# A change to a kernel

A Trainium2 kernel in raw Bass. Each change is traced through the code before it is run; then its result is given, and at the end why.

## The inputs

The reference program's inputs, by name, type and shape:

~~~text
x: float32 [12500, 128]
src: int32 [200000]
dst: int32 [200000]
edge_weight: float32 [200000]
L0_gnn_W: float32 [1, 128]
L1_gnn_W_n: float32 [4, 128, 64]
L1_gnn_a_src: float32 [4, 64]
L1_gnn_a_dst: float32 [4, 64]
L1_gnn_mlp_W1: float32 [256, 256]
L1_gnn_mlp_b1: float32 [256]
L1_gnn_mlp_W2: float32 [256, 128]
L1_gnn_mlp_b2: float32 [128]
L2_gnn_W: float32 [128, 128]
L2_gnn_b: float32 [128]
L3_gnn_We1: float32 [257, 128]
L3_gnn_be1: float32 [128]
L3_gnn_We2: float32 [128, 128]
L3_gnn_be2: float32 [128]
L3_gnn_Wu1: float32 [256, 128]
L3_gnn_bu1: float32 [128]
L3_gnn_Wu2: float32 [128, 128]
L3_gnn_bu2: float32 [128]
L3_gnn_gamma: float32 [128]
L3_gnn_beta: float32 [128]
~~~

## The kernel

This version passes the check below. Parts that the changes do not touch are left out, as marked.

~~~python
from contextlib import ExitStack
import concourse.bass as bass
from concourse import mybir
F32 = mybir.dt.float32
BF16 = mybir.dt.bfloat16
I32 = mybir.dt.int32
U8 = mybir.dt.uint8
ALU = mybir.AluOpType
ACT = mybir.ActivationFunctionType
AX = mybir.AxisListType
P = 128
N = 12500
F = 128
E = 200000
H = 4
DH = 64
NT = -(-N // P)
NP = NT * P
NLAST = N - (NT - 1) * P
NB = 16
EB = NB * P
B = -(-E // EB)
ELAST = E - (B - 1) * EB
PAD_NODE = NP - 1
RANKS = N + 4 * P + 4
TILES = -(-E // P)
GR = -(-TILES // 4)
SIZE = [min(4, TILES - 4 * g) for g in range(GR)]
QB, BASE, REL = 64, 32, 0
# ... lines 30 to 36 stand in the diff
FETCHED0 = [NB * b + NB - 1 for b in range(9, 90, APART)]
W0, W1, XR = F + 1, H * DH + H + 1, F + 8
GX = 18
assert B <= P and ELAST % P == 64
def one_hot(eng, out, iota, index, weight=None):
    if weight is None:
        return eng.tensor_scalar(out, iota, index, None, ALU.is_equal)
    return eng.tensor_scalar(out, iota, index, weight, ALU.is_equal, ALU.mult)
def prog(nc, a, out, stop=99, debug=False):
    kind = "ExternalOutput" if debug else "Internal"
    def dram(name, shape, dt):
        return nc.dram_tensor(name, shape, dt, kind=kind).ap()
    wcol_d = dram("wcol_d", (P, B * NB), F32)
    pen_d = dram("pen_d", (B * NB, P + 1), F32)
    rowpen_d = dram("rowpen_d", (2, B, NB), F32)
    lrrow_d = dram("lrrow_d", (B, EB), U8)
    base_d = dram("base_d", (B, NB), I32)
# ... lines 54 to 62 left out
    far_d = dram("far_d", (sum(map(len, FETCHED)), P), I32)
    lrn_d = dram("lrn_d", (NT, P), BF16)
    with ExitStack() as top:
        def sb(name, shape, dt=F32, ctx=top):
            return ctx.enter_context(nc.sbuf_tensor(name, shape, dt))
        iota = sb("iota", [P, P])
        iotap = sb("iotap", [P, 1])
        ident = sb("ident", [P, P])
        ones = sb("ones", [P, P])
        eps = sb("eps", [P, 1])
        gout, dinv, dn = sb("gout", [P, NT], I32), sb("dinv", [P, NT]), sb("dn", [P, NT, 2])
        idx = sb("idx", [P, B, NB])
        lr = sb("lr", [P, B, NB], BF16)
        regs = sb("regs", [P, B * NB], I32)
        s_far = [top.enter_context(nc.semaphore(f"s_far{i}")) for i in range(DEEP)]
        first = top.enter_context(ExitStack())
        lrf = sb("lrf", [P, B, NB], F32, first)
        wn, vs = sb("wn", [P, H, DH], F32, first), sb("vs", [P, 2 * H], F32, first)
        wb = sb("wb", [P, F], F32, first)
        num = dict(grank=sb("grank", [P, NT], I32, first), gnode=sb("gnode", [P, NT], I32, first), degn=sb("degn", [P, NT], F32, first),
# ... lines 83 to 91 stand in the diff
        with ExitStack() as ctx:
            acc = sb("acc0", [P, 1, RANKS], F32, ctx)
            with nc.psum_tensor("hist", [NT, P], F32) as hist:
                with ExitStack() as ring:
                    rows = sb("rows0", [P, 32, 4, W0], F32, ring)
                    tables = dict(wcol=wcol_d, pen=pen_d, rowpen=rowpen_d, lrrow=lrrow_d, base=base_d, rel=rel_d, qbase=qbase_d,
                                  t0=t0_d, bd=bd_d, xp=xp_d)
                    prepare(nc, sb, acc, rows, wn, vs, consts, a, tables)
                    if stop <= 0:
                        return
                    for i, n in enumerate((16, 16, 16, 16, 8)):
                        consts["landed"][i] += 16 * n
                    edge_soft(nc, sb, 1, t0_d, acc, hist, dict(consts, rows=rows, src=a["src"]), d)
                    for i, n in enumerate((32, 32, 20, 20, 19)):
                        consts["landed"][i + 3] += 16 * n
                    for k in range(len(FETCHED0)):
                        consts["far"][k % DEEP] += 16 * P
# ... lines 109 to 112 left out
                node0(nc, sb, acc, wn, vs, consts, a, d)
# ... lines 114 to 117 left out
        edge_soft(nc, sb, H, t1_d, big, None, dict(consts, dn=dn, dinv=dinv, gout=gout), d)
# ... lines 119 to 122 left out
        node1(nc, sb, big, dn, dinv, gout, consts, a, d)
# ... lines 124 to 127 left out
        consts["flist"] = sb("flist", [33, max(map(len, FETCHED)) * P], I32)
        edge_light(nc, sb, "sum", t2_d, big, dict(consts, dn=dn, w=w, a=a), d)
        node2(nc, sb, big, dinv, w, consts, a, d)
        if stop <= 5:
            return
        edge_light(nc, sb, "mlp", t3_d, big, dict(consts, bet=w["bet"], crow=a["L3_gnn_We1"][2 * F:2 * F + 1, :]), dict(d, dst=bd_d))
        node3(nc, sb, big, gout, w, consts, a, d, out)
def prepare(nc, sb, acc, rows, wn, vs, c, a, d):
    ident, iota, iotap, ones, idx, lr, regs, lrf, hi, lo, wb = (
        c[n] for n in ("ident", "iota", "iotap", "ones", "idx", "lr", "regs", "lrf", "hi", "lo", "wb"))
# ... lines 138 to 141 left out
    with ExitStack() as ctx:
        def s(name, shape, dt=F32):
            return sb(name, shape, dt, ctx)
        def sem(name):
            return ctx.enter_context(nc.semaphore(name))
# ... lines 147 to 165 left out
        ti = [ctx.enter_context(nc.psum_tensor(f"ti{i}", [P, 4, P], F32)) for i in range(2)]
        tp = [ctx.enter_context(nc.psum_tensor(f"tp{i}", [P, 4, P], F32)) for i in range(2)]
        offp = ctx.enter_context(nc.psum_tensor("offp", [P, 1], F32))
        pv = ctx.enter_context(nc.psum_tensor("pv", [P, 2 * H], F32))
        side = ctx.enter_context(nc.psum_tensor("side", [P, 512], F32))
        wbp, zp, c0 = side[:, 0:F], side[0:B, F:F + 1], side[0:B, F + 1:F + 1 + NB]
        s_iota, s_made, s_idx, s_off, s_tp, s_ev = (sem(n) for n in ("s_iota", "s_made", "s_idx", "s_off", "s_tp", "s_ev"))
        s_src, s_dst, s_w = c["s_in"]
# ... lines 174 to 176 left out
        block = ctx.enter_context(nc.Block(no_gpsimd_drain=True))
# ... lines 178 to 193 left out
        def _(e):
            e.iota(ii[:, :], [[1, P]], base=0, channel_multiplier=0).then_inc(s_iota, 1)
            e.iota(ip[:, :], [[1, 1]], base=0, channel_multiplier=1).then_inc(s_iota, 1)
            for g in range(GX):
                b16, q = divmod(g, QT)
                e.wait_ge(s_idx, q + 1)
                for j in range(4):
                    t = 4 * q + j
                    e.indirect_dma_start(rows[:, g, j, 0:F], None, a["x"],
                                         bass.IndirectOffsetOnAxis(ap=idx[:, b16, t:t + 1].bitcast(I32), axis=0)
                                         ).then_inc(c["s_g"][g // 4], 16)
# ... lines 205 to 271 left out
        def _(e):
            e.wait_ge(s_made, CONST)
            e.wait_ge(s_made, SRCF)
            for q in range(QT):
                if q >= 2:
                    e.wait_ge(s_idx, q - 1)
                for j in range(4):
                    t = 4 * q + j
                    last = e.transpose(ti[q % 2][:, j, 0:B], srcf[:, t * P:(t + 1) * P], ident[0:B, 0:B])
# ... lines 281 to 288 left out
            for k in range(4 * QT):
# ... lines 290 to 298 left out
                for j in range(4):
                    t = 4 * q + j
                    last = e.transpose(tp[k % 2][:, j, 0:B], (wrow, hif, lof, rel)[m][:, t * P:(t + 1) * P], ident[0:B, 0:B])
                last.then_inc(s_tp, 1)
        @block.vector
        def _(e):
# ... lines 305 to 313 left out
            e.tensor_copy(iota[:, :], ii[:, :])
            e.tensor_copy(iotap[:, :], ip[:, :])
            e.memset(ones[:, :], 1.0)
            e.memset(c["eps"][:, :], 1e-5)
            e.drain()
            one_hot(e, ident[:, :], iota[:, :], iotap[:, 0:1])
            e.tensor_scalar(tri[:, :], iota[:, :], iotap[:, 0:1], None, ALU.is_gt)
# ... lines 321 to 384 left out
                e.memset(x[:, B - 1, ELAST // P + 1:NB], 200.0)
            e.drain()
            e.tensor_copy(lr[:, :, :], lrf[:, :, :])
            for q in range(4):
                e.wait_ge(c["s_g"][q], 16 * 16)
                score(flat[:, 16 * q:16 * q + 16, :], 16)
    for i, n in enumerate((3, 7, 3)):
        c["come"][i] += 16 * n
def dump(nc, src, dst):
    with nc.semaphore("s_dump" + dst.tensor.name) as s, nc.Block() as block:
        @block.sync
        def _(e):
            e.dma_start(dst, src).then_inc(s, 16)
            e.wait_ge(s, 16)
def load_values(nc, engine, ap, most):
    _, v = nc.values_load_multi_w_load_instructions(ap, engines=(engine,), min_val=0, max_val=most,
                                                    skip_runtime_bounds_check_because="no rank is above N")
# ... lines 402 to 408 stand in the diff
        def s(name, shape, dt=F32):
            return sb(f"{name}_{mode}", shape, dt, ctx)
        def ps(name, shape):
            return ctx.enter_context(nc.psum_tensor(f"{name}_{mode}", shape, F32))
        def sem(name):
            return ctx.enter_context(nc.semaphore(f"{name}_{mode}"))
        rows = s("rows", [P, NR, 4, F])
        idx, lr, regs = c["idx"], c["lr"], c["regs"]
        lanes = ([], FETCHED[1] if mlp else [])
        lane = {t: (q, k) for q, tiles in enumerate(lanes) for k, t in enumerate(tiles)}
# ... lines 419 to 425 stand in the diff
            crowb = s("crowb", [P, F])
            dw = s("dw", [P, ND, 4, F])
            ST = s("ST", [P, 2, 4, P])
            pre = [ps(f"pre{i}", [P, 4, P]) for i in range(2)]
            s_base = sem("s_base")
            s_edge = [sem(f"s_edge{i}") for i in range(NW)]
            s_dw = [sem(f"s_dw{i}") for i in range(ND)]
            s_st, s_ex, s_pre, s_gelu = sem("s_st"), sem("s_ex"), sem("s_pre"), sem("s_gelu")
        else:
            we2, we2T = s("we2", [P, F]), s("we2T", [P, F])
            be2, be9, betc, buc = s("be2", [P, 1]), s("be9", [P, 9]), s("betc", [P, 1]), s("buc", [P, 1])
            bu2, be3 = s("bu2", [3, F]), s("be3", [3, F])
            v9, v9r, v9p = s("v9", [9, F]), s("v9r", [9, F]), s("v9p", [9, 3, F], BF16)
            mask, degf, deg = s("mask", [9, 6]), s("degf", [NT, P]), s("deg", [NT, 3, P], BF16)
            pw = ps("pw", [P, 4, P])
            s_w, s_dd, s_p, s_pv = sem("s_w"), sem("s_dd"), sem("s_p"), sem("s_pv")
            many = [len(tiles) for tiles in FETCHED]
            fcol, fidx = s("fcol", [P, sum(many)]), s("fidx", [sum(many), P], I32)
            px = ps("px", [P, P])
            s_fx = sem("s_fx")
        flist = c["flist"]
        frow = [s(f"frow{q}", [P, DEEP, F]) for q in range(2)]
        s_far, before = [c["s_in"], c["s_far"]], [list(c["come"]), list(c["far"])]
        s_g, landed = c["s_g"], list(c["landed"])
        s_init, s_S, s_mm, s_add = sem("s_init"), sem("s_S"), sem("s_mm"), sem("s_add")
        block = ctx.enter_context(nc.Block(no_gpsimd_drain=True))
        def near(g):
            return sum(4 * g + j not in lane for j in range(SIZE[g]))
        byte = table.rearrange("n f -> (n f)").bitcast(U8).rearrange("(o x) -> o x", o=1)
        def rows_of(e, engine, q, k, p, n):
            r0 = load_values(nc, engine, flist[32 * q:32 * q + 1, k * P + p:k * P + p + n], N * F * 4)
            for i in range(n):
                e.dma_start(frow[q][p + i:p + i + 1, k % DEEP, :].bitcast(U8), byte[:, bass.ds(r0[i], F * 4)]
                            ).then_inc(s_far[q][k % DEEP], 16)
        def gathered(g):
            return s_g[g % NR], landed[g % NR] + 16 * sum(near(k) for k in range(g % NR, g + 1, NR))
        def windows(g):
            return s_dw[g % ND], 16 * sum(SIZE[k] for k in range(g % ND, g + 1, ND))
        @block.sync
        def _(e):
            if not mlp:
                a, wt = c["a"], c["w"]
                row = lambda n, k: a[n].rearrange("(o f) -> o f", o=1).broadcast_to([k, F])
                col = lambda n: a[n].rearrange("(p o) -> p o", o=1)
                e.dma_start(we2[:, :], a["L3_gnn_We2"]).then_inc(s_w, 16)
                e.dma_start(wt["wu"][:, :, :], a["L3_gnn_Wu1"].rearrange("(k p) j -> p k j", p=P)).then_inc(s_w, 16)
                e.dma_start(wt["we"][:, :, :], a["L3_gnn_We1"][0:2 * F, :].rearrange("(k p) j -> p k j", p=P)).then_inc(s_w, 16)
                e.dma_start(wt["wu2"][:, :], a["L3_gnn_Wu2"]).then_inc(s_w, 16)
                e.dma_start(wt["wg"][:, :], a["L2_gnn_W"]).then_inc(s_w, 16)
                e.dma_start(wt["bg"][:, :], row("L2_gnn_b", P)).then_inc(s_w, 16)
                for t, n in ((be2, "L3_gnn_be2"), (betc, "L3_gnn_beta"), (buc, "L3_gnn_bu1")):
                    e.dma_start(t[:, :], col(n), allow_slow_non_contiguous=True).then_inc(s_w, 16)
                for t, n, k in ((wt["be"], "L3_gnn_be1", P), (wt["bet"], "L3_gnn_beta", P), (wt["gam"], "L3_gnn_gamma", P),
                                (bu2, "L3_gnn_bu2", 3), (be3, "L3_gnn_beta", 3)):
                    e.dma_start(t[:, :], row(n, k)).then_inc(s_w, 16)
                e.wait_ge(s_fx, 3)
                e.dma_start(d["far"], fidx[:, :]).then_inc(s_dd, 16)
                e.wait_ge(s_dd, 16)
                for q in range(2):
                    if many[q]:
                        e.dma_start(flist[32 * q:32 * q + 1, 0:many[q] * P],
                                    d["far"][q * many[0]:q * many[0] + many[q], :].rearrange("t e -> (t e)").rearrange("(o x) -> o x", o=1)
                                    ).then_inc(s_dd, 16)
                listed = 16 + 16 * sum(n > 0 for n in many)
# ... lines 490 to 496 left out
            for g in range(GR):
                b, q = divmod(g, NQ)
                if q == 0:
                    if b >= NW:
                        e.wait_ge(s_ex, (b - NW + 1) * NQ)
                    e.dma_start(lrb[:, b % NW, :], d["lrrow"][b:b + 1, :].broadcast_to([P, EB])).then_inc(s_edge[b % NW], 16)
                    r0 = load_values(nc, SP, regs[BASE:BASE + 1, b * NB:(b + 1) * NB], N)
                if g >= ND:
                    e.wait_ge(s_ex, g - ND + 1)
                for j in range(SIZE[g]):
                    e.dma_start(dw[:, g % ND, j, :], d["dst"][bass.ds(r0[4 * q + j], P), :]).then_inc(s_dw[g % ND], 16)
        @block.gpsimd
        def _(e):
            for g in range(GR):
                if g >= NR:
                    e.wait_ge(s_mm, g - NR + 1)
                b, q = divmod(g, NQ)
                for j in range(SIZE[g]):
                    t = 4 * q + j
                    if 4 * g + j in lane:
                        continue
                    e.indirect_dma_start(rows[:, g % NR, j, :], None, table,
                                         bass.IndirectOffsetOnAxis(ap=idx[:, b, t:t + 1].bitcast(I32), axis=0)
                                         ).then_inc(s_g[g % NR], 16)
        if mlp:
            @block.scalar
            def _(e):
                for g in range(GR):
                    e.wait_ge(s_pre, g + 1)
                    v = rows[:, g % NR, 0:SIZE[g], :]
                    e.activation(v, v, ACT.Gelu).then_inc(s_gelu, 1)
                    k, step = divmod(g - (lanes[1][0] // 4 - 4 * APART), 4 * APART)
                    if 0 <= k < len(lanes[1]) and step * 6 < P:
                        rows_of(e, mybir.EngineType.Activation, 1, k, 6 * step, min(6, P - 6 * step))
        @block.tensor
        def _(e):
            e.wait_ge(s_init, 1)
            if not mlp:
                e.wait_ge(s_fx, 1)
                e.transpose(px[0:sum(many), :], fcol[:, :], c["ident"][:, :]).then_inc(s_fx, 1)
                wt = c["w"]
                e.wait_ge(s_w, 16 * 14)
                e.transpose(pw[:, 0, :], we2[:, :], c["ident"][:, :])
                e.transpose(pw[0:NT, 3, :], c["dn"][:, :, 0], c["ident"][:, :]).then_inc(s_p, 1)
                e.wait_ge(s_pv, 1)
                e.matmul(pw[:, 1, :], we2T[:, :], wt["wu"][:, 1, :], start=True, stop=True)
                e.matmul(pw[0:9, 2, :], be9[:, :], wt["wu"][:, 1, :], start=True, stop=True).then_inc(s_p, 1)
                e.wait_ge(s_pv, 2)
                e.matmul(pw[:, 0, 0:1], wt["wu"][:, 0, :], betc[:, :], start=True, stop=True).then_inc(s_p, 1)
            def expand(g):
                sw, nw = windows(g)
                e.wait_ge(sw, nw)
                if g >= 2:
                    e.wait_ge(s_pre, g - 1)
                e.wait_ge(s_st, g + 1)
                for j in range(SIZE[g]):
# ... lines 553 to 561 stand in the diff
                else:
                    sg, ng = gathered(g)
                    e.wait_ge(sg, ng)
                for j in range(SIZE[g]):
                    x = rows[:, g % NR, j, :]
                    if not mlp and 4 * g + j in lane:
# ... lines 568 to 574 stand in the diff
            if mlp:
                expand(0)
            for i in range(GR + lag):
                g = i - lag
                if mlp and i + 1 < GR:
                    expand(i + 1)
                if g < 0:
                    continue
                b, q = divmod(g, NQ)
                if q == 0:
                    r0 = load_values(nc, PE, regs[REL:REL + 1, b * NB:(b + 1) * NB], 3 * P)
                place(g, r0[4 * q:4 * q + 4])
        @block.vector
        def _(e):
            e.tensor_copy(iop[:, 0, :], c["iota"][:, :])
            if mlp:
                e.wait_ge(s_base, 32)
                e.tensor_copy(iop[:, 1, :], crowb[:, :])
                e.tensor_copy(iop[:, 2, :], c["bet"][:, :])
            e.memset(zb[:, :], 0.0)
            e.drain().then_inc(s_init, 1)
            if not mlp:
                for q in [q for q in range(2) if many[q]]:
                    f0, f1 = q * many[0], q * many[0] + many[q]
                    b0 = FETCHED[q][0] // NB
# ... lines 600 to 602 left out
                e.tensor_copy(fidx[:, :], px[0:sum(many), :])
# ... lines 604 to 612 left out
                p9 = c["iotap"][0:9, 0:1]
# ... lines 614 to 652 left out
            def spread(g):
                b, q = divmod(g, NQ)
                if q == 0:
                    e.wait_ge(s_edge[b % NW], 16 * (b // NW + 1))
                if g >= 2:
                    e.wait_ge(s_ex, g - 1)
                n = SIZE[g]
                one_hot(e, ST[:, g % 2, 0:n, :].rearrange("p t e -> p (t e)"),
                        lrb[:, b % NW, 4 * q * P:(4 * q + n) * P], c["iotap"][:, 0:1]).then_inc(s_st, 1)
            def hot(g):
                b, q = divmod(g, NQ)
                if g >= NS:
                    e.wait_ge(s_mm, g - NS + 1)
                n = SIZE[g]
                e.tensor_tensor(S[:, g % NS, 0:n, :], iop[:, 0, :].unsqueeze(1).broadcast_to([P, n, P]),
                                lr[:, b, 4 * q:4 * q + n].unsqueeze(2).broadcast_to([P, n, P]),
                                ALU.is_equal).then_inc(s_S, 1)
            def finish(g):
                sg, ng = gathered(g)
                e.wait_ge(sg, ng)
                b, q = divmod(g, NQ)
                for j in range(SIZE[g]):
                    t = 4 * q + j
                    x = rows[:, g % NR, j, :]
                    if 4 * g + j in lane:
                        n, k = lane[4 * g + j]
                        e.wait_ge(s_far[n][k % DEEP], before[n][k % DEEP] + 16 * P * (k // DEEP + 1))
                        x = frow[n][:, k % DEEP, :]
                    e.scalar_tensor_tensor(rows[:, g % NR, j, :], iop[:, 1, :], w[:, b, t:t + 1], x, ALU.mult, ALU.add)
                e.wait_ge(s_ex, g + 1)
                e.drain()
                v = rows[:, g % NR, 0:SIZE[g], :]
                e.tensor_tensor(v, v, pre[g % 2][:, 0:SIZE[g], :], ALU.add).then_inc(s_pre, 1)
            def add(g, r0):
# ... lines 687 to 712 stand in the diff
                    most = min(16, GR - g)
                    r0 = load_values(nc, DVE, regs[QB:QB + 1, g:g + most], N)
                add(g, r0[g % 16])
            e.drain()
    for k in range(len(FETCHED[1]) if mlp else 0):
        c["far"][k % DEEP] += 16 * P
    for g in range(GR):
        c["landed"][g % NR] += 16 * sum(not mlp or 4 * g + j not in FETCHED[1] for j in range(SIZE[g]))
CHAIN = ("score", "scoreT", "scan1", "row1", "scanI", "col1", "scan2", "row2", "scanJ", "col2", "scan3", "exp",
         "sum1", "row3", "scanT", "col3", "sum2", "row4", "scanK", "col4", "norm", "wT", "wc")
def edge_soft(nc, sb, heads, table, acc, hist, c, d):
    gat = heads > 1
    GB, last_sizes = (8, [7]) if gat else (16, [8, 8, 8, 5, 5, 5])
    TB = 4 * GB
    sizes = [GB] * ((GR - sum(last_sizes)) // GB) + last_sizes
    NBAT = len(sizes)
    first = [sum(sizes[:b]) for b in range(NBAT)]
    batch = [b for b in range(NBAT) for _ in range(sizes[b])]
    assert len(batch) == GR
    blocks = 2 if gat else 1
    wid = H * DH if gat else F
    width = W1 if gat else W0
    NR, NS, LB = 2 * GB, 2 if gat else 4, 8
    AHEAD = NR - 2
    STEPS, ROOT, LEAN = 6, 28, 1 if gat else 0
    count = [TB if gat else min(4 * n, TILES - 4 * f) for f, n in zip(first, sizes)]
    fetched = [min(4 * n, TILES - 4 * f) for f, n in zip(first, sizes)]
    PE, DVE, SP = mybir.EngineType.PE, mybir.EngineType.DVE, mybir.EngineType.SP
    ident, ones, idx, lr, regs = c["ident"], c["ones"], c["idx"], c["lr"] if heads > 1 else c["lrf"], c["regs"]
    with ExitStack() as ctx:
        def s(name, shape, dt=F32):
            return sb(f"{name}_h{heads}", shape, dt, ctx)
        def ps(name, shape):
            return ctx.enter_context(nc.psum_tensor(f"{name}_h{heads}", shape, F32))
        def sem(name):
            return ctx.enter_context(nc.semaphore(f"{name}_h{heads}"))
        rows = s("rows", [P, NR, 4, width]) if gat else c["rows"]
        early = 0 if gat else GX
        lane = {} if gat else {t: k for k, t in enumerate(FETCHED0)}
        S = s("S", [P, NS, 4, P])
        zb = s("zb", [P, 512], BF16)
# ... lines 754 to 775 left out
        pn = [ps(f"pn{i}", [P, blocks, 512]) for i in range(2)]
        iop = ps("iop", [P, P + 1])
        small = ps("small", [P, 512])
        scT, rp, cp, ap = small[:, 0:P], small[0:1, P:2 * P], small[:, 2 * P:2 * P + 1], small[:, 2 * P + 8:2 * P + 8 + blocks]
        wp = ps("wp", [P, 2, TB * heads])
        if gat:
# ... lines 782 to 784 left out
            ex = ps("ex", [P, TB, 3, H])
# ... lines 786 to 789 left out
        else:
            ho, lo = s("ho", [P, 2, 4, NT], BF16), s("lo1", [P, 2, 4, P], BF16)
            xw = s("xw", [P, 4 * (GX - GB), F])
            frow = s("frow", [P, DEEP, W0])
            flist = s("flist", [1, len(FETCHED0) * P], I32)
            byte = table.rearrange("n f -> (n f)").bitcast(U8).rearrange("(o x) -> o x", o=1)
            s_far, s_list = c["s_far"], sem("s_list")
            s_zero = sem("s_zero")
            HEAD, NUMBER = 44, GR - sum(last_sizes)
# ... lines 799 to 801 left out
            nump = ps("np", [P, 512])
# ... lines 803 to 805 left out
        s_init, s_chain, s_S, s_sca, s_mm, s_add = (sem(n) for n in ("s_init", "s_chain", "s_S", "s_sca", "s_mm", "s_add"))
        block = ctx.enter_context(nc.Block(no_gpsimd_drain=True))
        def at(b, name):
            return b * len(CHAIN) + CHAIN.index(name) + 1
        def signal(b):
            return c["s_g"][b - NBAT] if NBAT - b < len(last_sizes) else s_gb[b % 2]
        def landed(b):
            if NBAT - b < len(last_sizes):
                return signal(b), c["landed"][b - NBAT] + 16 * fetched[b]
            own = [fetched[k] if gat else max(0, fetched[k] - max(0, 4 * GX - 4 * first[k])) - len(apart(k)) for k in range(b % 2, b + 1, 2)]
            return signal(b), 16 * sum(own)
# ... lines 817 to 820 left out
        def far_row(e, t):
            k = lane[t]
            e.wait_ge(s_far[k % DEEP], 16 * P * (k // DEEP + 1))
            return frow[:, k % DEEP, :]
        def fetch(e, t):
            k = lane[t]
            if k >= DEEP:
                e.wait_ge(s_sca, FETCHED0[k - DEEP] // 4 + 1)
            for p in range(0, P, 16):
                r0 = load_values(nc, SP, flist[0:1, k * P + p:k * P + p + 16], N * W0 * 4)
                for i in range(16):
                    e.dma_start(frow[p + i:p + i + 1, k % DEEP, :].bitcast(U8), byte[:, bass.ds(r0[i], W0 * 4)]
                                ).then_inc(s_far[k % DEEP], 16)
        def stages(i):
            b = 0 if i < 0 else batch[i] + 1 if i < GR else NBAT
# ... lines 836 to 840 left out
        def counted(i):
            return [] if gat or i < 0 else [g for g in ((2 * i, 2 * i + 1) if i < HEAD else (i + HEAD,)) if g < GR]
        @block.sync
        def _(e):
# ... lines 845 to 848 left out
            for b in range(NBAT):
                n, have, t0 = count[b], fetched[b], 4 * first[b]
                if gat:
                    for k in range(0, have, LB):
# ... lines 853 to 860 left out
                        r0 = load_values(nc, SP, regs[BASE:BASE + 1, m * LB:m * LB + many], N)
                        for t in range(many):
                            e.dma_start(dw[:, b % 2, k + t, :], d["xp"][bass.ds(r0[t], P), F:F + 3 * H // 2]).then_inc(s_dw[m % 4], 16)
# ... lines 864 to 885 left out
        def _(e):
            for g in range(early, GR):
                if g >= NR:
                    e.wait_ge(s_mm, g - NR + 1)
                for j in range(SIZE[g]):
# ... lines 891 to 893 left out
                    e.indirect_dma_start(rows[:, g % NR, j, :], None, table,
                                         bass.IndirectOffsetOnAxis(ap=idx[:, b16, t:t + 1].bitcast(I32), axis=0)
                                         ).then_inc(signal(batch[g]), 16)
        @block.scalar
        def _(e):
# ... lines 899 to 916 left out
            def scale(g):
# ... lines 918 to 920 left out
                for j in range(SIZE[g] - own_tiles(g)):
                    t = 4 * (g - first[b]) + j
                    for h in range(heads):
                        v = rows[:, g % NR, j, h * DH:(h + 1) * DH] if gat else rows[:, g % NR, j, 0:F]
# ... lines 925 to 928 left out
            for i in range(-STEPS, GR):
                if gat and i == ROOT:
                    e.wait_ge(s_dn, 16)
                    e.activation(dinv[:, :], dn[:, :, 0], ACT.Sqrt, bias=ones[:, 0:1]).then_inc(s_sq, 1)
                for b, step in stages(i):
                    if step == 0:
                        caps(b)
                    if step == 0 and b == 0 and not gat:
                        e.wait_ge(s_init, 1)
                        for k in range(0, RANKS, 512):
                            n = min(512, RANKS - k)
                            last = e.copy(acc[:, 0, k:k + n], zb[:, 0:n])
# ... lines 941 to 951 left out
        def _(e):
            e.wait_ge(s_init, 1)
            if hist is not None:
                e.matmul(hist[:, :], zb[:, 0:NT], zb[:, 0:P], start=True, stop=False)
            def turn(b, after, out, x):
                e.wait_ge(s_chain, at(b, after))
                n = x.shape[0]
                e.transpose(out, x, ident[0:n, 0:n]).then_inc(s_chain, 1)
# ... lines 960 to 975 left out
            def chain_end(b, step):
# ... lines 977 to 983 left out
                if step == 4:
                    e.wait_ge(s_chain, at(b, "scanK"))
                    if not gat:
                        e.matmul(ap, ones[0:1, :], al[:, :], start=True, stop=True)
                    else:
                        for k in range(2):
                            e.matmul(ap[k * DH:(k + 1) * DH, :], ones[0:1, 0:DH], al[:, k:heads:2], start=True, stop=True)
                    turn(b, "scanK", cp[0:n, :], lines[b].J[:, 1:n + 1] if not gat else line[:, 0:n])
            def expand(g):
# ... lines 993 to 996 left out
                if 4 * g % LB == 0:
                    e.wait_ge(s_dw[m % 4], 16 * sum(min(LB, TILES - k * LB) for k in range(m % 4, m + 1, 4)))
                e.wait_ge(s_st, g + 1)
                for j in range(SIZE[g]):
# ... lines 1001 to 1004 left out
            def clear(g):
                if g >= 2:
                    e.wait_ge(s_add, g - 1)
                for k in range(blocks):
                    e.matmul(pn[g % 2][:, k, :], zb[:, 0:P], zb[:, :], start=True, stop=False)
# ... lines 1010 to 1013 left out
            def place(g, j, r0):
                last_tile = j == SIZE[g] - 1
                for k in range(blocks):
                    last = e.matmul(pn[g % 2][:, k, bass.ds(r0, P)], rows[:, g % NR, j, k * P:(k + 1) * P],
                                    S[:, g % NS, j, :], start=False, stop=last_tile)
                if last_tile:
                    last.then_inc(s_mm, 1)
            def tally(g):
                e.wait_ge(s_ho, g + 1)
                for j in range(SIZE[g]):
                    last = e.matmul(hist[:, :], ho[:, g % 2, j, :], lo[:, g % 2, j, :], start=False, stop=False)
                last.then_inc(s_hm, 1)
            def number():
                e.matmul(hist[:, :], zb[:, 0:NT], zb[:, 0:P], start=False, stop=True).then_inc(s_hm, 1)
# ... lines 1028 to 1031 left out
                e.matmul(nump[0:NT, P + 1:P + 2], ones[0:NT, 0:NT], last, start=True, stop=True).then_inc(s_off, 1)
                e.wait_ge(s_num, 3)
                for k, t in enumerate((cnt, pos, node)):
                    last = e.transpose(nump[:, P + 8 + k * NT:P + 8 + (k + 1) * NT], t[:, :], ident[0:NT, 0:NT])
                last.then_inc(s_off, 1)
            for i in range(-AHEAD if gat else -STEPS, GR):
# ... lines 1038 to 1040 left out
                if i >= 0:
                    if i % 4 == 0:
                        most = min(16, TILES - 4 * i)
                        r0 = load_values(nc, PE, regs[REL:REL + 1, 4 * i:4 * i + most], 3 * P)
                    clear(i)
                    half = SIZE[i] if gat and any(step == 5 for _, step in todo) else min(2, SIZE[i])
                    for j in range(half):
                        place(i, j, r0[4 * (i % 4) + j])
# ... lines 1049 to 1052 left out
                if i >= 0:
                    for j in range(half, SIZE[i]):
                        place(i, j, r0[4 * (i % 4) + j])
# ... lines 1056 to 1059 left out
                if gat and i + AHEAD < GR:
                    expand(i + AHEAD)
        @block.vector
        def _(e):
            e.tensor_copy(iop[:, 0:P], c["iota"][:, :])
            e.tensor_copy(iop[:, P:P + 1], c["iotap"][:, 0:1])
            e.memset(zb[:, :], 0.0)
# ... lines 1067 to 1090 left out
            def chain_first(b, step):
# ... lines 1092 to 1094 left out
                if step == 0:
                    sg, ng = landed(b)
                    if ng > 0:
                        e.wait_ge(sg, ng)
                    if not gat and b == GX // GB and GX % GB:
                        e.wait_ge(c["s_g"][GX // 4], 16 * 4 * (GX % 4))
# ... lines 1101 to 1107 left out
                    u = first[b] % NR
                    assert not gat or u + ng <= NR
                    sw = rows[:, u:min(NR, u + ng), :, wid:wid + heads]
                    sv = sc[:, 0:4 * ng, :].rearrange("p (g t) h -> p g t h", t=4)
                    if not gat:
                        last = e.tensor_copy(sv[:, 0:min(ng, NR - u)], sw)
                        if u + ng > NR:
                            last = e.tensor_copy(sv[:, NR - u:ng], rows[:, 0:u + ng - NR, :, wid:wid + heads])
# ... lines 1116 to 1215 left out
            def hot(g):
                if g >= NS:
                    e.wait_ge(s_mm, g - NS + 1)
                n = SIZE[g]
                b16, t = divmod(4 * g, NB)
                e.tensor_tensor(S[:, g % NS, 0:n, :], iop[:, 0:P].unsqueeze(1).broadcast_to([P, n, P]),
                                lr[:, b16, t:t + n].unsqueeze(2).broadcast_to([P, n, P]),
                                ALU.is_equal).then_inc(s_S, 1)
            def halves(g):
                n = SIZE[g]
# ... lines 1226 to 1232 left out
            def number():
                n = c["num"]
                e.tensor_scalar(ntri[:, :], c["iota"][0:NT, :], c["iotap"][0:NT, 0:1], None, ALU.is_gt)
                e.tensor_scalar(node[:, :], c["iotap"][0:NT, 0:1].broadcast_to([NT, P]), float(P), None, ALU.mult)
                e.wait_ge(s_hm, GR + 1)
# ... lines 1238 to 1240 left out
                e.tensor_tensor(node[:, :], node[:, :], c["iota"][0:NT, :], ALU.add)
# ... lines 1242 to 1268 left out
            def scale(g):
# ... lines 1270 to 1272 left out
                for j in range(SIZE[g] - own_tiles(g), SIZE[g]):
                    t = 4 * (g - first[b]) + j
                    v = rows[:, g % NR, j, 0:H * DH].rearrange("p (h d) -> p h d", h=H)
# ... lines 1276 to 1278 left out
            def spread(g):
# ... lines 1280 to 1284 left out
                n = SIZE[g]
# ... lines 1286 to 1288 left out
            def add(g, r0):
# ... lines 1290 to 1293 left out
                if g == first[batch[g]]:
                    v = acc[:, :, bass.ds(r0, 1)]
                    e.tensor_tensor(v, v, alpha[:, :].unsqueeze(2), ALU.mult)
                    e.drain()
                w = acc[:, :, bass.ds(r0, 4 * P)]
                e.tensor_tensor(w, w, pn[g % 2][:, :, :], ALU.add).then_inc(s_add, 1)
            if gat:
                spread(0)
            for i in range(-AHEAD if gat else -STEPS, GR + 1):
# ... lines 1303 to 1307 left out
                if i >= 1:
                    g = i - 1
                    if g % 16 == 0:
                        r0 = load_values(nc, DVE, regs[QB:QB + 1, g:min(g + 16, GR)], N)
                    add(g, r0[g % 16])
# ... lines 1313 to 1317 left out
                if gat and 0 <= i + 1 < GR:
                    hot(i + 1)
                for b, step in todo[-1:]:
                    chain_second(b, step)
                if not gat and 0 <= i + 1 < GR:
                    hot(i + 1)
# ... lines 1324 to 1331 left out
                if gat and 0 <= i + 1 < GR:
                    scale(i + 1)
                if gat and 0 <= i + 1 + AHEAD < GR:
# ... lines 1335 to 1344 left out
        last = e.bn_aggr(mv[:, j, :], st[:, j, :])
# ... lines 1346 to 1350 left out
def node0(nc, sb, acc, wn, vs, c, a, d):
    ACTE = mybir.EngineType.Activation
    ident = c["ident"]
    with ExitStack() as ctx:
        def s(name, shape, dt=F32):
            return sb(f"n0_{name}", shape, dt, ctx)
        def ps(name, shape):
            return ctx.enter_context(nc.psum_tensor(f"n0_{name}", shape, F32))
        def sem(name):
            return ctx.enter_context(nc.semaphore(f"n0_{name}"))
# ... lines 1361 to 1372 left out
        pa, pe, pt = ps("pa", U4), ps("pe", U4), ps("pt", U4)
        ph = ps("ph", [P, 4, 512])
        s_in, come = c["s_in"], list(c["come"])
# ... lines 1376 to 1379 left out
        block = ctx.enter_context(nc.Block(no_gpsimd_drain=True))
        def load_x(e, u):
            t, n = unit(u)
            e.dma_start(xi[u % 3][:, 0:n, :], d["x"][t * P:(t + n) * P, :].rearrange("(t p) f -> p t f", p=P)).then_inc(s_in[u % 3], 16)
        def load_lr(e, u):
            t, n = unit(u)
            e.dma_start(lr[u % 3][:, 0:n * P], d["lrn"].rearrange("(o t) p -> o (t p)", o=1)[:, t * P:(t + n) * P]
                        .broadcast_to([P, n * P])).then_inc(s_in[u % 3], 16)
# ... lines 1388 to 1408 left out
        def _(e):
            for u in range(UNITS):
                t, n = unit(u)
                e.wait_ge(s_row, u + 1)
                for j in range(n):
                    e.indirect_dma_start(d["xp"], bass.IndirectOffsetOnAxis(ap=grank[:, t + j:t + j + 1], axis=0),
                                         xs[u % NX][:, j, :], None).then_inc(s_sc[u % NX], 16)
            for i in range(NX):
                e.wait_ge(s_sc[i], 16 * sum(unit(u)[1] for u in range(i, UNITS, NX)))
        @block.tensor
        def _(e):
            def turn_acc(u):
# ... lines 1421 to 1424 left out
                for j in range(n):
                    last = e.transpose(pa[:, j, :], win[u % 2][:, j, :], ident[:, :])
# ... lines 1427 to 1436 left out
            def turn(u):
# ... lines 1438 to 1441 left out
                for j in range(n):
                    last = e.transpose(pt[:, j, :], xs[u % NX][:, j, 0:F], ident[:, :])
# ... lines 1444 to 1464 left out
        def _(e):
            e.activation(warm[:, :], c["eps"][:, :], ACT.Sqrt, bias=c["eps"][:, 0:1])
            def window(u):
                t, n = unit(u)
                r0 = load_values(nc, ACTE, rb[:, t:t + n], N)
                if u >= 2:
                    e.wait_ge(s_A, u - 1)
                for j in range(n):
                    last = e.copy(win[u % 2][:, j, :], acc[:, 0, bass.ds(r0[j], P)])
                last.then_inc(s_win, 1)
            def deviate(u):
                n = unit(u)[1]
                e.wait_ge(s_y, u + 1)
                e.activation(dev[u % 2][:, 0:n, :], mv[u % 2][:, 0:n, 1:2], ACT.Sqrt, bias=c["eps"][:, 0:1]).then_inc(s_dev, 1)
            def normal(u):
                n = unit(u)[1]
                e.wait_ge(s_rs, u + 1)
                if u >= NX:
                    e.wait_ge(s_sc[u % NX], 16 * sum(unit(k)[1] for k in range(u % NX, u, NX)))
# ... lines 1484 to 1512 left out
        def _(e):
# ... lines 1514 to 1519 left out
            def mask(u):
                n = unit(u)[1]
                e.wait_ge(s_in[u % 3], come[u % 3] + 32 * (u // 3 + 1))
                if u >= 2:
                    e.wait_ge(s_E, u - 1)
                one_hot(e, Es[u % 2][:, 0:n, :].rearrange("p t f -> p (t f)"), lr[u % 3][:, 0:n * P], c["iotap"][:, 0:1]
# ... lines 1526 to 1569 left out
    for i in range(3):
        c["come"][i] += 32 * len(range(i, UNITS, 3))
def node1(nc, sb, big, dn, dinv, gout, c, a, d):
    ident = c["ident"]
    with ExitStack() as ctx:
        def s(name, shape, dt=F32):
            return sb(f"n1_{name}", shape, dt, ctx)
        def ps(name, shape):
            return ctx.enter_context(nc.psum_tensor(f"n1_{name}", shape, F32))
        def sem(name):
            return ctx.enter_context(nc.semaphore(f"n1_{name}"))
# ... lines 1581 to 1589 left out
        ph = [ps(f"ph{i}", [P, 2, 4 * P]) for i in range(2)]
        po = [ps(f"po{i}", U4) for i in range(2)]
        pt = [ps(f"pt{i}", U4) for i in range(2)]
        s_w, s_w2 = sem("s_w"), sem("s_w2")
        s_in, come = c["s_in"], list(c["come"])
# ... lines 1595 to 1597 left out
        block = ctx.enter_context(nc.Block(no_gpsimd_drain=True))
        def load(e, u):
            t, n = unit(u)
            e.dma_start(xi[u % 3][:, 0:n, :], d["xp"][t * P:(t + n) * P, 0:F].rearrange("(t p) f -> p t f", p=P)
                        ).then_inc(s_in[u % 3], 16)
# ... lines 1603 to 1625 left out
        def _(e):
# ... lines 1627 to 1649 left out
            def turn(u):
# ... lines 1651 to 1654 left out
                for j in range(n):
                    last = e.transpose(pt[u % 2][:, j, :], t2[u % 2][:, j, :], ident[:, :])
# ... lines 1657 to 1665 left out
        def _(e):
# ... lines 1667 to 1671 left out
            def deviate(u):
                n = unit(u)[1]
                e.wait_ge(s_y, u + 1)
                e.activation(dev[u % 2][:, 0:n, :], mv[u % 2][:, 0:n, 1:2], ACT.Sqrt, bias=c["eps"][:, 0:1]).then_inc(s_dev, 1)
# ... lines 1676 to 1709 left out
        def _(e):
            e.wait_ge(s_w2, 32)
            def settle(u):
                n = unit(u)[1]
                e.wait_ge(s_in[u % 3], come[u % 3] + 16 * (u // 3 + 1))
# ... lines 1715 to 1743 left out
    for i in range(3):
        c["come"][i] += 16 * len(range(i, UNITS, 3))
SIZES3 = (1, 2, 3, 3, 3, 3, 3, 3, 2, 2)
CHUNKS = [range(sum(SIZES3[:k]), sum(SIZES3[:k + 1])) for k in range(len(SIZES3))]
# ... lines 1748 to 1753 left out
def node2(nc, sb, big, dinv, w, c, a, d):
    ident = c["ident"]
    with ExitStack() as ctx:
        def s(name, shape, dt=F32):
            return sb(f"n2_{name}", shape, dt, ctx)
        def ps(name, shape):
            return ctx.enter_context(nc.psum_tensor(f"n2_{name}", shape, F32))
        def sem(name):
            return ctx.enter_context(nc.semaphore(f"n2_{name}"))
# ... lines 1763 to 1767 left out
        pa, pt = [ps(f"pa{i}", U4) for i in range(2)], [ps(f"pt{i}", U4) for i in range(2)]
        pg = [ps(f"pg{i}", [P, 4, 2, F]) for i in range(2)]
# ... lines 1770 to 1772 left out
        block = ctx.enter_context(nc.Block(no_gpsimd_drain=True))
# ... lines 1774 to 1825 left out
        def _(e):
# ... lines 1827 to 1833 left out
            def turn(u):
# ... lines 1835 to 1838 left out
                for j in range(n):
                    last = e.transpose(pt[u % 2][:, j, :], big[:, 0, (t + j) * P:(t + j + 1) * P], ident[:, :])
# ... lines 1841 to 1923 left out
def node3(nc, sb, big, gout, w, c, a, d, out):
    ident = c["ident"]
    with ExitStack() as ctx:
        def s(name, shape, dt=F32):
            return sb(f"n3_{name}", shape, dt, ctx)
        def ps(name, shape):
            return ctx.enter_context(nc.psum_tensor(f"n3_{name}", shape, F32))
        def sem(name):
            return ctx.enter_context(nc.semaphore(f"n3_{name}"))
# ... lines 1933 to 1938 left out
        ve, bits, sq, far, mid, own = (s(x, [P, 8 * max(SIZES3), 1]) for x in ("ve", "bits", "sq", "far", "mid", "own"))
        pt, pu, po = ([ps(f"{x}{i}", [P, 4 * P]) for i in range(2)] for x in ("pt", "pu", "po"))
        s_in, come = c["s_in"], list(c["come"])
# ... lines 1942 to 1944 left out
        block = ctx.enter_context(nc.Block(no_gpsimd_drain=True))
        def sent(upto):
            i = upto % 12 // 3
            return s_o[i], 16 * sum(unit(k)[1] for k in range(upto + 1) if k % 12 // 3 == i)
# ... lines 1949 to 1951 left out
        def slot(k, second):
            base = sum(count(m) + count(m - 1) for m in range(k))
# ... lines 1954 to 1960 left out
        def load(e, u):
            t, n = unit(u)
            for k in range(3):
                e.dma_start(dg[u % 3][3 * k:3 * k + 3, 0:n * P].rearrange("k (t p) -> k t p", p=P),
                            d["deg"][t:t + n, :, :].rearrange("t k p -> k t p")).then_inc(s_in[u % 3], 16)
# ... lines 1966 to 1973 left out
        def _(e):
            for u in range(UNITS):
                t, n = unit(u)
                e.wait_ge(s_res, u + 1)
                for j in range(n):
                    e.indirect_dma_start(out, bass.IndirectOffsetOnAxis(ap=gout[:, t + j:t + j + 1], axis=0),
                                         z[u % 12][:, j, :], None, bounds_check=N - 1, oob_is_err=False
                                         ).then_inc(s_o[u % 12 // 3], 16)
            for i in range(4):
                e.wait_ge(s_o[i], 16 * sum(unit(u)[1] for u in range(UNITS) if u % 12 // 3 == i))
        @block.tensor
        def _(e):
            def turn(u):
# ... lines 1987 to 1989 left out
                for j in range(n):
                    last = e.transpose(pt[u % 2][:, j * P:(j + 1) * P], big[:, 0, (t + j) * P:(t + j + 1) * P], ident[:, :])
                last.then_inc(s_T, 1)
            def hidden(u):
# ... lines 1994 to 1998 left out
                e.wait_ge(s_in[u % 3], come[u % 3] + 48 * (u // 3 + 1))
# ... lines 2000 to 2067 left out
        def _(e):
# ... lines 2069 to 2096 left out
            def inverse(k):
# ... lines 2098 to 2101 left out
                e.tensor_tensor(far[:, 0:n, :], x[:, :, 1:2], x[:, :, 4:5], ALU.subtract)
# ... lines 2103 to 2105 left out
                e.tensor_tensor(q, far[:, 0:n, :], far[:, 0:n, :], ALU.mult)
# ... lines 2107 to 2131 left out
    for i in range(3):
        c["come"][i] += 48 * len(range(i, UNITS, 3))
# ... lines 2134 to 2159 left out
~~~

## The check

Each version is built for the chip and then run in the instruction-level simulator with its race detector on. The run must end, and the outputs must be finite and agree with the reference within bounds. A version can fail by a data race, a semaphore race, a deadlock, NaN or inf, wrong values, a read of memory that it has not written, or a refusal by the build. The simulator fills memory that was never written with NaN and refuses most reads of bytes that still belong to an earlier tile.

## Change 1, to the kernel above

~~~diff
--- before.py
+++ after.py
@@ -30,7 +30,7 @@
 DRANKS = NP + 2 * P
 BIG = 1.0e30
 SEED = 1597463007.0
-RING = 8
+RINGS = 16
 APART = 6
 FETCHED = ([], [NB * b + NB - 1 for b in range(6, 96, APART)])
 DEEP = 3
@@ -83,9 +83,9 @@
                    rb=sb("rb", [1, NT], I32, first))
         hi = sb("hi", [P, B, NB], F32, first)
         lo = sb("lo", [P, B, NB], F32, first)
-        s_g = [top.enter_context(nc.semaphore(f"s_ring{i}")) for i in range(RING)]
+        s_g = [top.enter_context(nc.semaphore(f"s_ring{i}")) for i in range(RINGS)]
         s_in = [top.enter_context(nc.semaphore(f"s_in{i}")) for i in range(3)]
-        consts = dict(s_g=s_g, landed=[0] * RING, s_in=s_in, come=[0] * 3, s_far=s_far, far=[0] * DEEP, iota=iota, iotap=iotap, ident=ident, ones=ones, eps=eps,
+        consts = dict(s_g=s_g, landed=[0] * RINGS, s_in=s_in, come=[0] * 3, s_far=s_far, far=[0] * DEEP, iota=iota, iotap=iotap, ident=ident, ones=ones, eps=eps,
                       idx=idx, lr=lr, regs=regs, lrf=lrf, hi=hi, lo=lo, wb=wb, num=num)
         d = dict(pen=pen_d, rowpen=rowpen_d, lrrow=lrrow_d, wcol=wcol_d, x=t0_d[:, 0:F],
                  deg=deg_d, lrn=lrn_d, far=far_d, t1=t1_d, t2=t2_d, t3=t3_d, xp=xp_d, bd=bd_d)
@@ -402,7 +402,8 @@
     return v
 def edge_light(nc, sb, mode, table, acc, c, d):
     mlp = mode == "mlp"
-    NR, NS, ND, NW = RING, 4, 4, 2
+    NR, NS, NP2, ND, NW = (8, 4, 2, 4, 2) if mlp else (16, 8, 4, 4, 2)
+    SOON, LATE = (1, 2) if mlp else (4, 3)
     PE, DVE, SP = mybir.EngineType.PE, mybir.EngineType.DVE, mybir.EngineType.SP
     NQ = NB // 4
     with ExitStack() as ctx:
@@ -419,7 +420,7 @@
         S = s("S", [P, NS, 4, P])
         zb = s("zb", [P, 512], BF16)
         iop = ps("iop", [P, 3, P])
-        pn = [ps(f"pn{i}", [P, 512]) for i in range(2)]
+        pn = [ps(f"pn{i}", [P, 512]) for i in range(NP2)]
         if mlp:
             lrb = s("lrb", [P, NW, EB], U8)
             w = s("w", [P, B, NB])
@@ -553,9 +554,9 @@
                     last = e.matmul(pre[g % 2][:, j, :], ST[:, g % 2, j, :], dw[:, g % ND, j, :], start=True, stop=True)
                 last.then_inc(s_ex, 1)
             def place(g, r0):
-                if g >= 2:
-                    e.wait_ge(s_add, g - 1)
-                e.matmul(pn[g % 2][:, :], zb[:, 0:P], zb[:, :], start=True, stop=False)
+                if g >= NP2:
+                    e.wait_ge(s_add, g - NP2 + 1)
+                e.matmul(pn[g % NP2][:, :], zb[:, 0:P], zb[:, :], start=True, stop=False)
                 e.wait_ge(s_S, g + 1)
                 if mlp:
                     e.wait_ge(s_gelu, g + 1)
@@ -568,7 +569,7 @@
                         n, k = lane[4 * g + j]
                         e.wait_ge(s_far[n][k % DEEP], before[n][k % DEEP] + 16 * P * (k // DEEP + 1))
                         x = frow[n][:, k % DEEP, :]
-                    last = e.matmul(pn[g % 2][:, bass.ds(r0[j], P)], x, S[:, g % NS, j, :],
+                    last = e.matmul(pn[g % NP2][:, bass.ds(r0[j], P)], x, S[:, g % NS, j, :],
                                     start=False, stop=(j == SIZE[g] - 1))
                 last.then_inc(s_mm, 1)
             lag = 1 if mlp else 0
@@ -687,26 +688,26 @@
                 e.drain()
                 e.wait_ge(s_mm, g + 1)
                 w = acc[:, 1, bass.ds(r0, 4 * P)]
-                e.tensor_tensor(w, w, pn[g % 2][:, :], ALU.add).then_inc(s_add, 1)
+                e.tensor_tensor(w, w, pn[g % NP2][:, :], ALU.add).then_inc(s_add, 1)
             def shift(u):
                 t, n = unit(u)
                 v = acc[:, 0, t * P:(t + n) * P].rearrange("p (t f) -> p t f", f=F)
                 e.tensor_tensor(v, v, iop[:, 2, :].unsqueeze(1).broadcast_to([P, n, F]), ALU.add)
-            lag = 2 if mlp else 1
             if mlp:
                 spread(0)
                 spread(1)
-            hot(0)
-            for i in range(GR + lag):
-                if i + 1 < GR:
-                    hot(i + 1)
+            for g in range(SOON):
+                hot(g)
+            for i in range(GR + LATE):
+                if i + SOON < GR:
+                    hot(i + SOON)
                 if mlp and i < GR:
                     finish(i)
                 if mlp and i + 2 < GR:
                     spread(i + 2)
                 if mlp and i % 15 == 8 and i // 15 < UNITS:
                     shift(i // 15)
-                g = i - lag
+                g = i - LATE
                 if g < 0:
                     continue
                 if g % 16 == 0:
~~~

### Trace

1. The hunks in order.
 - Constants: `RING = 8` becomes `RINGS = 16`.
 - `prog`: `s_g` gets 16 semaphores, `landed` 16 counters.
 - `edge_light` header: sum mode gets NR=16, NS=8, NP2=4; mlp keeps 8, 4, 2. New names are `SOON, LATE` = (4, 3) for sum and (1, 2) for mlp.
 - `pn`: 4 PSUM tensors in sum mode, 2 in mlp.
 - `place`: the wait on `s_add` and the bank index use NP2.
 - The placing matmul writes `pn[g % NP2]`.
 - `add` and the vector loop: `pn[g % NP2]`, a prologue of SOON `hot` calls, and adds LATE groups behind.

2. PSUM, sum mode. `iop` is 3*128*4 = 1536 B and takes one bank. The four `pn` take 2048 B each, so four banks. `pw` is 2048 B, one bank, and `px` is 512 B, one bank. That makes seven of the eight banks. mlp has `iop`, two `pn` and two `pre`, which is five. It fits.

3. SBUF, sum mode. One `rows` slot is 4*128*4 = 2048 B, so `rows` grows from 16384 to 32768 B and `S` from 8192 to 16384 B. The printed mode tensors (`we2`, `we2T`, `v9`, `deg` and so on) are about 6 KB, `frow` is 3072 B, and `zb` 1024 B. The outer tensors (`idx` 6272, `lr` 3136, `regs` 6272, the small ones) come to about 19 KB, `flist` 15*128*4 = 7680 B, and the `w` weights about 7 KB. The declaration of `big` is left out; two blocks of RANKS=13016 floats would be 104128 B. The sum is near 197 KB against about 213 KB usable, so no refusal follows from the printed lines.

4. The `pn` and `S` rings in sum mode. Place(0..3) takes no `s_add` wait and writes four different banks. Place(4) waits `s_add >= 1`, which add(0) gives after reading `pn[0]`. Place(100) waits 97, so add(96) has read `pn[0]`. For `S`, hot(8) waits `s_mm >= 1`, and the prologue hot(0..3) needs nothing. Both reuse distances agree with their waits.

5. Does the vector schedule block itself? At trip i it runs hot(i+4), which waits `s_mm >= i-3`, that is place(i-4) done. Place(i-4) needs `s_add >= i-7`, and adds up to i-4 were issued by trip i-1. At i=20, hot(24) needs s_mm 17, place(16) needs s_add 13, and add(16) was issued at i=19. The tail runs to i = GR+2 = 393, giving add(390), the last. GR = 391, from TILES = 1563. In mlp, hot(i+1) and add(i-2) are the old order. `r0` is loaded at g = 0, 16, ... before use. The schedule itself has no cycle.

6. The gather ring in sum mode. `lane` is empty, so near(g) = SIZE[g], 4 or 3. Gpsimd issues g=0..15 freely and waits `s_mm >= 1` before g=16, which reuses slot 0 after place(0). Slot reuse is right. The question is whether `landed[g % NR]` states the true starting value of each `s_g`, now that the array is longer.

7. Other users of `s_g`. `prepare` increments `c["s_g"][g // 4]` for g = 0..17, so semaphores 0..4 get 16, 16, 16, 16 and 8 gathers: 256, 256, 256, 256, 128. `prog` books the same with `enumerate((16, 16, 16, 16, 8))`. These agree, and positive indices do not move with the length.

8. `edge_soft` with heads=1 has `signal(b)`: `return c["s_g"][b - NBAT] if NBAT - b < len(last_sizes) else s_gb[b % 2]`. The list `last_sizes` has six entries, so the last five batches use indices -5..-1. With eight semaphores those were 3, 4, 5, 6, 7. With sixteen they are 11, 12, 13, 14, 15. The booking in `prog` is absolute and unchanged: `for i, n in enumerate((32, 32, 20, 20, 19)): consts["landed"][i + 3] += 16 * n`. The sizes of those five batches are 8, 8, 5, 5, 5 groups, hence 32, 32, 20, 20, 19 tiles, since the last group holds 3. The largest FETCHED0 tile is 16*87+15 = 1407, below 4*360 = 1440 where these batches begin, so none of these gathers is skipped.

9. Does heads=1 itself still work? `landed(b)` returns `c["landed"][b - NBAT] + 16 * fetched[b]`, read with the same negative index. For b-NBAT = -5 it waits on s_g[11] for 0+512, and the gathers of that batch give exactly 512. The wait on `c["s_g"][GX // 4]`, index 4, for 16*4*2 = 128 is met by `prepare`. This phase completes on its own counts.

10. State after that phase, real against booked:
 - s_g[0..2]: 256, booked 256.
 - s_g[3]: 256, booked 256+512 = 768.
 - s_g[4]: 128, booked 640.
 - s_g[5], [6], [7]: 0, booked 320, 320, 304.
 - s_g[11..15]: 512, 512, 320, 320, 304, booked 0.

 With heads=4, `last_sizes` is [7], and NBAT - b < 1 holds for no batch, so `s_gb` serves them all and nothing is repaired. Lines 109-112 and 119-127 of `prog` are partly left out; the old bookings were exact without any further increment to these indices, and no hunk touches those lines.

11. edge_light "sum" on PE. Place(0), (1) and (2) wait for 256+64 = 320 on s_g[0..2] and are met. Place(3) runs `e.wait_ge(sg, ng)` with s_g[3] and 768+64 = 832. Gpsimd's four gathers of group 3 take it from 256 to 320. The next increments to s_g[3] come from g=19, which waits `s_mm >= 4`; that is place(3)'s own increment. Gpsimd gets through g=18 and stops. Vector does add(0..2), then waits `s_mm >= 4` in add(3). PE, Pool and Vector all stand still.

12. Could another fault come sooner? The slots booked too low, 11..15, would let a wait for 64 pass at 512 before the data lands, and the matmul would read rows in flight. That is place(11), behind place(3) on the same PE queue, so it is never reached. In sum mode `finish` is not called, so no other reader uses `gathered`. The groups before 3 have correct waits on `s_S`, `s_g` and `s_add`.

13. Weighing. The new rings and banks are consistent. The certain fault is the negative indexing of `s_g` in `edge_soft` against the absolute `landed[i + 3]`. It leaves PE waiting for 832 on a semaphore that stops at 320, on every schedule. The early pass at slot 11 lies behind it. The forecast is a hang in the sum pass of `edge_light` at group 3.

Verdict before the run: it deadlocks (chance of passing: 3 in 100).

### Result

The version deadlocked.

~~~text
DeadlockException: Deadlock detected!
simulate(): machine quiescent with 5 timeline(s) still parked — deadlock:
  Core 0: PL waits for PE, PE waits for PL.
  Core 0: PL is stuck at I-103581 (RegisterMove, just before kernel.py:519): s_mm_sum (Sem220) is 3 and must be >= 4. PE I-108549 (Matmult, kernel.py:572) would add 1, but comes 7 instructions after I-185409, where PE is stuck; 387 more instructions would add to it.
  Core 0: PE is stuck at I-185409 (FusedRegOps, just before kernel.py:572): s_ring3 (Sem106) is 320 and must be >= 832. PL I-103582 (DMACopy, kernel.py:519) would add 16, but comes 1 instruction after I-103581, where PL is stuck; 276 more instructions would add to it.
  Core 0: SP is stuck at I-126233 (EventSemaphore, just before kernel.py:1785): barrier_Pool_Activation_PE_DVE_SP_release (Sem97) is 0 and must be >= 1. PL I-126235 (EventSemaphore, just before kernel.py:1801) would add 4, but comes 2976 instructions after I-103581, where PL is stuck; 3 more instructions would add to it.
  Core 0: DVE is stuck at I-186963 (FusedRegOps, just before kernel.py:691): s_mm_sum (Sem220) is 3 and must be >= 4. PE I-108549 (Matmult, kernel.py:572) would add 1, but comes 7 instructions after I-185409, where PE is stuck; 387 more instructions would add to it.
  Core 0: ACT is stuck at I-126227 (EventSemaphore, just before kernel.py:1866): barrier_Pool_Activation_PE_DVE_SP_release (Sem97) is 0 and must be >= 1. PL I-126235 (EventSemaphore, just before kernel.py:1801) would add 4, but comes 2976 instructions after I-103581, where PL is stuck; 3 more instructions would add to it.
~~~

## Trying a fix

Step 11 found this: PE waits for 832 on s_ring3, which holds 320, while PL and DVE wait for s_mm_sum 4 at 3. Steps 8 and 10 give the source. The booking must name the last five semaphores, as both reads in edge_soft already do.

~~~diff
--- before.py
+++ after.py
@@ -104,5 +104,5 @@
                     edge_soft(nc, sb, 1, t0_d, acc, hist, dict(consts, rows=rows, src=a["src"]), d)
                     for i, n in enumerate((32, 32, 20, 20, 19)):
-                        consts["landed"][i + 3] += 16 * n
+                        consts["landed"][i - 5] += 16 * n
                     for k in range(len(FETCHED0)):
                         consts["far"][k % DEEP] += 16 * P
~~~

With i from 0 to 4 the booking reaches indices -5 to -1, the semaphores that the last five batches raise. Group 3 then waits for 256 + 64 = 320, and group 11 for 512 + 64 = 576, so the early pass goes too. The later mlp pass still uses slots 0 to 7 with their own totals. The risk left is a left-out use of `s_g`, or a fault in the deeper rings that the hang hid. The printed counts make both unlikely. Chance of passing: 91 in 100.

The patched version stopped with an error in the simulator.

~~~text
RuntimeError: Attempt to wait on semaphore #131 n3_s_res but uncleared and last updated by s_wn
~~~

### A second try, on top of the first

The hang is gone, so the first cause held; it hid a second fault. Semaphore #131, now `n3_s_res`, was last raised under the name `s_wn` and never cleared. The hang message gave `s_ring3` 106 and `s_mm_sum` 220, so numbers mostly climb. `RINGS = 16` takes eight more for the whole kernel, and likely node3 therefore reaches used numbers that it missed before. The repair can return all eight while 16 slots stay. Giving slots g and g+8 one semaphore would race. One semaphore per two neighbouring groups does not: both places wait for the pair's full count, and the first refill follows `s_mm` of the pair's first place, thus after every increment that either wait counted.

~~~diff
--- before.py
+++ after.py
@@ -31,5 +31,5 @@
 BIG = 1.0e30
 SEED = 1597463007.0
-RINGS = 16
+RINGS = 8
 APART = 6
 FETCHED = ([], [NB * b + NB - 1 for b in range(6, 96, APART)])
@@ -460,5 +460,7 @@
                             ).then_inc(s_far[q][k % DEEP], 16)
         def gathered(g):
-            return s_g[g % NR], landed[g % NR] + 16 * sum(near(k) for k in range(g % NR, g + 1, NR))
+            per = NR // RINGS
+            i = g // per % RINGS
+            return s_g[i], landed[i] + 16 * sum(near(k) for k in range(min(GR, (g // per + 1) * per)) if k // per % RINGS == i)
         def windows(g):
             return s_dw[g % ND], 16 * sum(SIZE[k] for k in range(g % ND, g + 1, ND))
@@ -519,5 +521,5 @@
                     e.indirect_dma_start(rows[:, g % NR, j, :], None, table,
                                          bass.IndirectOffsetOnAxis(ap=idx[:, b, t:t + 1].bitcast(I32), axis=0)
-                                         ).then_inc(s_g[g % NR], 16)
+                                         ).then_inc(s_g[g // (NR // RINGS) % RINGS], 16)
         if mlp:
             @block.scalar
@@ -719,5 +721,5 @@
         c["far"][k % DEEP] += 16 * P
     for g in range(GR):
-        c["landed"][g % NR] += 16 * sum(not mlp or 4 * g + j not in FETCHED[1] for j in range(SIZE[g]))
+        c["landed"][g // (NR // RINGS) % RINGS] += 16 * sum(not mlp or 4 * g + j not in FETCHED[1] for j in range(SIZE[g]))
 CHAIN = ("score", "scoreT", "scan1", "row1", "scanI", "col1", "scan2", "row2", "scanJ", "col2", "scan3", "exp",
          "sum1", "row3", "scanT", "col3", "sum2", "row4", "scanK", "col4", "norm", "wT", "wc")
~~~

Eight ring semaphores restore the numbering of the passing kernel, and indices -5 to -1 are 3 to 7 again. In sum mode place(2p) also waits for group 2p+1, whose gathers need only `s_mm >= 2p - 14`, so no cycle arises; group 390 stands alone and is counted alone. In mlp `NR // RINGS` is 1 and nothing moves. The risk is a left-out use of the rings or a fault later in the kernel, which weighs little. Chance of passing: 90 in 100.

The patched version passed the check.

The run confirms the patched version in the simulator; it was not run on a chip. The patch cures both faults and keeps 16 row slots, but returns the list to eight semaphores. An even group's `place` now also waits for its neighbour's gathers. With eight entries `i - 5` names the same semaphores as `i + 3`, so this run does not test that hunk; the first try's run, which got past the hang with sixteen, does. That eight extra semaphores shifted the numbering is a guess at left-out lines, and no run shows that all eight had to be returned. Sharing one semaphore between slots g and g+8 races unless `place(g)` counts all gathers of group g+8 too; a wait for both groups' full count would be safe there too.

## Why change 1 failed

The rule is in the code: a wait's target must be the increments already made to that same semaphore plus those that the wait is meant to cover. Before the change the list had eight entries, so -5..-1 met the booked 3..7. A chip would hang too, since every instruction that could still add to `s_g[3]` comes after the `s_mm` wait at which Pool is stuck.

The second run adds a rule: the simulator refuses a wait on a semaphore number that was last updated under another name and not cleared. Likely the eight extra semaphores moved a later allocation onto such a number.

A semaphore may serve two neighbouring groups. An increment that a wait did not count is safe when ordered after the wait, or after the increments that the wait counted. The gathers of the next pair on the same semaphore follow the first `place`, which has waited for the whole pair.

The trace in hindsight. The forecast of a hang at group 3 was right, and steps 8 and 10 decided it. The build and the run settle step 3's open space sum, which rested on the left-out declaration of `big`. They also confirm step 10's assumption that left-out lines add nothing to `s_g[3]`. Step 12's second fault, the early pass at slot 11, was never reached; the patched version lacks it, because with eight entries the negative indices meet the booked ones. The trace weighed PSUM and SBUF but not what eight more semaphores do to later allocations. The first try's run showed a semaphore error in `node3` that the hang had hidden.

To carry over. When a shared list of semaphores changes length, check every user that indexes it from the end against the bookkeeping that indexes it from the start. Recount real value against booked value per semaphore at the start of the next phase. Count the semaphores of the whole kernel too, as space is counted.
